# A change to a kernel

A Trainium2 kernel in raw Bass. Each change is traced through the code before it is run; then its result is given, and at the end why.

## The inputs

From the reference program:

~~~python
kernel_name = 'mk_early_fusion_d1_tok_img1024_r4_550f61'
~~~

The reference program's inputs, by name, type and shape:

~~~text
x: float32 [16, 3, 256, 256]
txt: float32 [16, 128, 256]
L0_tok_scharr: float32 [2, 1, 3, 3]
L0_attn_qkv_w: float32 [768, 256]
L0_attn_qkv_b: float32 [768]
L0_attn_proj_w: float32 [256, 256]
L0_attn_proj_b: float32 [256]
L0_ffn_gate_w: float32 [8, 256]
L0_ffn_gate_b: float32 [8]
L0_ffn_w1: float32 [8, 256, 352]
L0_ffn_b1: float32 [8, 352]
L0_ffn_w3: float32 [8, 256, 352]
L0_ffn_b3: float32 [8, 352]
L0_ffn_w2: float32 [8, 352, 256]
L0_ffn_b2: float32 [8, 256]
L0_ffn_sw1: float32 [256, 352]
L0_ffn_sb1: float32 [352]
L0_ffn_sw3: float32 [256, 352]
L0_ffn_sb3: float32 [352]
L0_ffn_sw2: float32 [352, 256]
L0_ffn_sb2: float32 [256]
~~~

## The kernel

This version passes the check below. Parts that the changes do not touch are left out, as marked.

~~~python
from contextlib import ExitStack
import concourse.bass as bass
from concourse import mybir
F32 = mybir.dt.float32
F16 = mybir.dt.float16
U32 = mybir.dt.uint32
I32 = mybir.dt.int32
ALU = mybir.AluOpType
ACT = mybir.ActivationFunctionType
AX = mybir.AxisListType.X
P = 128
IMG = 256
C = 256
KC = C // P
# ... lines 15 to 20 left out
HID = 352
HC = 3
HLAST = HID - 2 * P
TW = 2 * P
TILES_PER = 4
# ... lines 26 to 30 left out
BLK = 8
# ... lines 32 to 36 left out
def need(eng, sem, value):
    if not (isinstance(value, int) and value <= 0):
        eng.wait_ge(sem, value)
def program(nc, x, txt, scharr, qkv_w, qkv_b, proj_w, proj_b, gate_w, gate_b, w1, b1, w3, b3, w2, b2,
# ... lines 41 to 43 left out
    E = w1.shape[0]
    EA = E + 1
# ... lines 46 to 48 left out
    NT = tile_count(B * N, E)
    NW = KC * HID
    xs_d = nc.dram_tensor("xs_scratch", (E * REGION, C), F32, kind="Internal").ap()
    ys_d = nc.dram_tensor("ys_scratch", (NT * TW, C), F32, kind="Internal").ap()
# ... lines 53 to 55 left out
    with ExitStack() as ctx:
# ... lines 57 to 59 left out
        before = sb("before", [P, E, E])
# ... lines 61 to 64 left out
        bias1 = sb("bias1", [P, HC, EA])
        bias3 = sb("bias3", [P, HC, EA])
# ... lines 67 to 75 left out
        tile_no = sb("tile_no", [1, NT])
# ... lines 77 to 82 left out
        tile_red = sb("tile_red", [1, 4, NT])
        tile_tab = sb("tile_tab", [1, 2, NT], I32)
        w1_h = sb("w1_h", [P, EA, KC, HID], F16)
        w1_l = sb("w1_l", [P, EA, KC, HID], F16)
        w3_h = sb("w3_h", [P, EA, KC, HID], F16)
        w3_l = sb("w3_l", [P, EA, KC, HID], F16)
        w2_h = sb("w2_h", [P, EA, HC, C], F16)
        w2_l = sb("w2_l", [P, EA, HC, C], F16)
        with ExitStack() as pa:
            def sa(name, shape, dt=F32):
                return pa.enter_context(nc.sbuf_tensor(name, shape, dt))
            stage = sa("stage", [P, 2 * NW + HC * C])
            nat = stage[:, 0:8 * C].rearrange("p (j c) -> p j c", c=C)
# ... lines 96 to 149 left out
            rows_b1 = flat[0:EA, 8 * P:11 * P].rearrange("p (c n) -> p c n", c=HC)
            rows_b3 = flat[0:EA, 11 * P:14 * P].rearrange("p (c n) -> p c n", c=HC)
# ... lines 152 to 155 left out
            h1 = sa("h1", [P, T, C])
            xn2 = sa("xn2", [P, 2, T, C])
            x2 = sa("x2", [P, 2, KC, N], F16)
            lgs = sa("lgs", [P, T, E])
            rmax = sa("rmax", [P, T])
            rex = sa("rex", [P, T, E])
            rsum = sa("rsum", [P, T])
            rinv = sa("rinv", [P, T])
            score = sa("score", [P, T, E])
            biased = sa("biased", [P, T, E])
            cmp1 = sa("cmp1", [P, T, E, E])
            cmp2 = sa("cmp2", [P, T, E, E])
            rank = sa("rank", [P, T, E])
            pick = sa("pick", [P, T, 2, E])
            pickw = sa("pickw", [P, T, 2, E])
            chosen = sa("chosen", [P, T, E], F16)
            chosen_n = sa("chosen_n", [P, E])
            slot = sa("slot", [P, T, E])
            slot_f = sa("slot_f", [P, T, 2])
            idx = sa("idx", [P, T, 2], U32)
        with ExitStack() as pe_:
            def se(name, shape, dt=F32):
                return pe_.enter_context(nc.sbuf_tensor(name, shape, dt))
            x2c = se("x2c", [P, 2, 2, KC, N], F16)
            h1c = se("h1c", [P, 2, T, C])
            u3 = se("u3", [P, 2, N])
            yg = se("yg", [P, 2, T, 2, C])
            acc = se("acc", [P, 2, T, C])
            hT_h = se("hT_h", [P, 2, HC, N], F16)
            hT_l = se("hT_l", [P, 2, HC, N], F16)
            tile_cmp = se("tile_cmp", [1, NT, E])
            tile_mul = se("tile_mul", [1, NT, E])
            moved = se("moved", [P, E, B * T, 2])
            b2b = se("b2b", [P, E, C])
            xg = se("xg", [P, 2, 2, C])
            xe_h = se("xe_h", [P, 2, KC, TW], F16)
            xe_l = se("xe_l", [P, 2, KC, TW], F16)
            yo = se("yo", [P, 2, 2, C])
# ... lines 194 to 199 stand in the diff
            "bias_done", "filt_done", "chain", "w_in", "w_hi", "w_lo",
            "x_in", "txt_in", "gsum", "gsum0", "gray", "gray_hi", "gray_lo", "gray_z", "gray_st", "strip", "conv", "edge", "hp", "var1", "rst1", "xn1", "xT", "xTh", "xTl",
            "qk", "q_bias", "q_rows", "vps", "vaug", "q_hi", "k_hi", "q_lo", "k_lo", "smax", "mx", "mxT", "av_half", "aug", "st", "exp", "av",
            "vz", "nwt1", "nwt2", "nws1", "nws2", "nmr1", "nmr2", "lnv1", "lnv2", "lnd", "rd", "aof", "aoh", "aol", "pj", "h1", "var2", "rst2", "xn2", "xT2", "x2h", "x2l",
            "lg", "lgs", "rexp", "chosen", "pos", "rt", "pp", "idx", "h1s", "h1_out", "x2_out", "scat",
            "stat1", "stat2",
            "total", "padidx", "padsc", "tab", "tabc",
            "xg0", "xg1", "xT3", "xeh", "xel", "up", "u3", "prod", "silu", "hl", "yps", "yo", "st0", "st1",
            "cx0", "cx1", "ch0", "ch1", "idxc", "g0", "g1", "cup", "cu3", "cprod", "csilu", "chl", "cyps", "gated", "bgated",
            "cacc", "cfirst", "cdone", "co0", "co1",
            "ex", "eh", "eup", "eu3", "eprod", "esilu", "ehl", "eyps", "eacc", "egated", "est")}
        N_CONST, N_CONST2 = 5, 8
        EARLY = 2
        TOT = N + T * E
        LATE = B - EARLY
        def mm3(out_ap, lh, ll, rh, rl, start, stop):
            nc.tensor.matmul(out_ap, lh, rh, start=start, stop=False)
            nc.tensor.matmul(out_ap, lh, rl, start=False, stop=False)
            return nc.tensor.matmul(out_ap, ll, rh, start=False, stop=stop)
        def row(v):
            return v.rearrange("(a n) -> a n", a=1)
        def rows_of(c):
            return P if c < HC - 1 else HLAST
        def bank_tiles(k):
# ... lines 224 to 229 stand in the diff
        def images(eng, body):
            for i in range(B):
                body(i, i % 2, i >= 1, i >= 2, i >= 3, i == B - 1)
        def after_next(i):
            return not (isinstance(i, int) and i + 2 >= B)
        def groups(eng, count, body, per=2, value=None):
            def group(j, end, size=per):
                seen = {}
                def read(at):
                    if at not in seen:
                        seen[at] = value(j + at)
                    return seen[at]
                for k in range(size):
                    body(j + k, k % 2, end and k == size - 1, *([lambda d, k=k: read(k + d)] if value else []))
            whole = (count - 1) // per
            group(0, False)
            with eng.Fori(1, whole) as u:
                group(per * u, False)
            group(per * whole, True, count - per * whole)
        def in_slot(n, par):
            return 8 * n + 8 * (2 - par)
        @block.sync
        def _(sp):
            def load_x(n):
                need(sp, s["gray_lo"], n)
                for f in range(2):
                    sp.dma_start(xin[:, f], x_r[n, f]).then_inc(s["x_in"], 16)
            def load_txt(n):
                need(sp, s["hp"], n)
                need(sp, s["xn1"], n)
                sp.dma_start(h[:, 2, :], txt[n]).then_inc(s["txt_in"], 16)
            def gray_out(n):
                sp.wait_ge(s["gray_lo"], n + 1)
                for a in range(2):
                    sp.dma_start(gray_d[a, 1:IMG + 1, :].rearrange("(f p) w -> p f w", p=P), gray_hl[:, a]).then_inc(s["gray_st"], 16)
            def strips(n):
                sp.wait_ge(s["gray_st"], 64 + 32 * n + 32)
                need(sp, s["conv"], 2 * n)
                for a in range(2):
                    for dx in range(3):
                        line = gray_d[a, 0:DXR, dx:dx + IMG]
                        src = bass.AP(tensor=line.tensor, offset=line.offset, ap=[line.ap[0], [32 * (IMG + 2), BLK], [1, IMG]])
                        sp.dma_start(strip[DXR * dx:DXR * (dx + 1), a], src).then_inc(s["strip"], 16)
            load_x(0)
            sp.wait_ge(s["q_rows"], 1)
            for part in (0, 32):
                sp.dma_start(bias_f[part:part + 1, :], row(qkv_b[0:C])).then_inc(s["consts_f"], 16)
            sp.dma_start(filt[:, :, :].rearrange("p j n -> p (j n)"), scharr.rearrange("a b c d -> b (a c d)").to_broadcast([P, 18])).then_inc(s["consts_f"], 16)
            for dst, src in ((sel, k_sel), (own_dx, k_own_dx)):
                sp.dma_start(dst[:], src).then_inc(s["consts_f"], 16)
            sp.wait_ge(s["gray_z"], 1)
            for a in range(2):
                sp.dma_start(gray_d[a, 0:1, :], gray_hl[0:1, a, 0, :]).then_inc(s["gray_st"], 16)
                sp.dma_start(gray_d[a, IMG + 1:IMG + 4, :], gray_hl[0:3, a, 0, :]).then_inc(s["gray_st"], 16)
            sp.dma_start(nat[:, 0:6, :], qkv_w.rearrange("(j p) c -> p j c", p=P)).then_inc(s["nat_in"], 16)
            sp.dma_start(ident[:], k_ident).then_inc(s["nat_in"], 16)
            sp.dma_start(nat[:, 6:8, :], proj_w.rearrange("(j p) c -> p j c", p=P)).then_inc(s["nat_in"], 16)
            sp.dma_start(gate_n[:, :], gate_w).then_inc(s["nat_in"], 16)
            sp.dma_start(rows_qb[:, :], qkv_b.rearrange("(j p) -> j p", p=P)).then_inc(s["nat_in"], 16)
            sp.wait_ge(s["pads"], 2)
            for dst, be, bs in ((rows_b1, b1, sb1), (rows_b3, b3, sb3)):
                f = dst[:, :, :].rearrange("e c p -> e (c p)")
                sp.dma_start(f[0:E, 0:HID], be).then_inc(s["rb_in"], 16)
                sp.dma_start(f[E:EA, 0:HID], row(bs)).then_inc(s["rb_in"], 16)
            gray_out(0)
            strips(0)
            load_txt(0)
            for dst, src in ((parity, k_parity), (mask_a, k_mask_a), (mask_t, k_mask_t)):
                sp.dma_start(dst[:], src).then_inc(s["consts"], 16)
            load_x(1)
            for dst, src in ((aug_k, k_aug_k), (mx, k_turn_c)):
                sp.dma_start(dst[:], src).then_inc(s["consts"], 16)
            for dst, src in ((bv, row(qkv_b[2 * C:3 * C])), (pb, row(proj_b)), (sb2b, row(sb2)), (gb, row(gate_b))):
                sp.dma_start(dst[:, :], src.to_broadcast([P, src.shape[1]])).then_inc(s["consts2"], 16)
            for dst, src in ((before, k_before), (tri, k_tri), (ebase, k_ebase), (tile_no, k_tile)):
                sp.dma_start(dst[:], src).then_inc(s["consts2"], 16)
            sp.wait_ge(s["strip"], 96)
            gray_out(1)
            load_x(2)
# ... lines 309 to 317 stand in the diff
                                 (d[0:HLAST, 2 * NW + 2 * C:2 * NW + 3 * C], a2[2 * P:])):
                    sp.dma_start(dst, src).then_inc(s["w_in"], 16)
            def store_h1(n):
                need(sp, s["h1s"], n + 1)
                sp.dma_start(h1_d[n], h1[:, :, :]).then_inc(s["h1_out"], 16)
            def store_x2(n):
                need(sp, s["x2l"], n + 1)
                sp.dma_start(x2_d[n], x2[:, :, :, :]).then_inc(s["x2_out"], 16)
            sp.wait_ge(s["setup_t"], 1)
            stage_in(E, 0)
            stage_in(0, 1)
            def body(i, par, back1, back2, back3, last):
                if i + 2 < B:
                    gray_out(i + 2)
                if i + 3 < B:
                    load_x(i + 3)
                if i + 2 < B:
                    strips(i + 2)
                if back2:
                    store_x2(i - 2)
                if i + 2 < B:
# ... lines 339 to 348 stand in the diff
            images(sp, body)
            sp.wait_ge(s["conv"], 2 * B)
            sp.wait_ge(s["h1_out"], 16 * EARLY)
            for n in range(EARLY):
                sp.dma_start(h1c[:, n], h1_d[n]).then_inc(s["eh"], 16)
            store_x2(B - 2)
            store_x2(B - 1)
            def rows(dram, r):
                return dram[bass.ds(r, TW), :].rearrange("(t p) d -> p t d", p=P)
            sp.wait_ge(s["total"], 1)
            sp.wait_ge(s["padidx"], 1)
            for e in range(E):
                behind = sp.value_load(pad_row[0:1, e:e + 1], min_val=0, max_val=E * REGION - TW)
                sp.dma_start(rows(xs_d, behind), zrow[:, :].rearrange("p (a c) -> p a c", a=1).to_broadcast([P, 2, C])).then_inc(s["padsc"], 16)
            sp.wait_ge(s["scat"], 96 * B)
            sp.wait_ge(s["padsc"], 16 * E)
            sp.wait_ge(s["tab"], 1)
            def load_tile(j, par, used):
                need(sp, s["xT3"], used)
                first = sp.value_load(tile_tab[0:1, 1, bass.ds(j, 1)], min_val=0, max_val=E * REGION - TW)
                sp.dma_start(xg[:, par], rows(xs_d, first)).then_inc(s[f"xg{par}"], 16)
            load_tile(0, 0, 0)
            load_tile(1, 1, 0)
# ... lines 372 to 380 stand in the diff
                sp.dma_start(x2c[:, par], x2_d[image_of(n)]).then_inc(s[f"cx{par}"], 16)
            def load_h1(n, par):
                need(sp, s["cacc"], 3 * n - 3)
                sp.dma_start(h1c[:, par], h1_d[image_of(n)]).then_inc(s[f"ch{par}"], 16)
            def image_of(m):
                return m + EARLY if not isinstance(m, int) or m < LATE else m - LATE
            sp.wait_ge(s["x2_out"], 16 * B)
            sp.wait_ge(s["h1_out"], 16 * B)
            sp.wait_ge(s["est"], 16 * EARLY)
            sp.wait_ge(s["eup"], 6 * EARLY)
            for m in range(2):
                load_x2(m, m)
                load_h1(m, m)
            def send(m, par):
                sp.wait_ge(s["cdone"], m + 1)
                sp.dma_start(out_r[image_of(m)], acc[:, par]).then_inc(s[f"co{par}"], 16)
            def body_c(m, par, last):
                if not isinstance(m, int) or m + 2 < LATE:
                    load_x2(m + 2, par)
                load_h1(m + 2, par)
                send(m, par)
            groups(sp, LATE, body_c)
            for m in range(LATE, B):
                send(m, m % 2)
            sp.wait_ge(s["co0"], 16 * (B // 2))
            sp.wait_ge(s["co1"], 16 * (B // 2))
        @block.tensor
        def _(pe):
            pe.wait_ge(s["nat_in"], 80)
            pe.wait_ge(s["rb_in"], 64)
            def turn(slot, in_, n):
                return nc.tensor.transpose(ps[:, slot // 4, P * (slot % 4):P * (slot % 4) + n], in_, ident[0:n, 0:n])
            for j in range(8):
                for k in range(KC):
                    turn(j * KC + k, nat[:, j, k * P:(k + 1) * P], P)
            for k in range(KC):
                turn(16 + k, gate_n[:, k * P:(k + 1) * P], E)
            turn(18, rows_qb[:, :], 6)
            for c in range(HC):
                turn(20 + c, rows_b1[:, c, :], EA)
                last = turn(24 + c, rows_b3[:, c, :], EA)
# ... lines 422 to 436 left out
            def turn_rows(src, sem, free=None):
                for k in range(KC):
                    if k == 1 and free is not None:
                        pe.wait_ge(s["h1"], free)
                    for t in range(T):
                        last = nc.tensor.transpose(ps[:, FB + k, t * P:(t + 1) * P], src[:, t, k * P:(k + 1) * P], ident[:, :])
# ... lines 443 to 634 left out
                smax(i, 3)
                attention(i, 2)
                masks_and_turn(i, 3)
                if not back1:
                    lows(1, 0)
                    conv(2, 0)
                elif not last:
                    pe.wait_ge(s["q_lo"], 4 * i + 6)
                if i + 2 < B:
                    conv(i + 2, 1)
                scores(i, 3)
                if i + 2 < B:
                    pe.wait_ge(s["edge"], 2 * i + 6)
                if not last:
                    pe.wait_ge(s["k_lo"], 2 * i + 3)
                else:
                    pe.wait_ge(s["h1"], 2 * i)
                if back1:
                    front_x2(i - 1)
            def early_up(k):
                c = k % HC
                m = rows_of(c)
                if c == 0:
                    pe.wait_ge(s["ex"], 16 * EARLY)
                need(pe, s["eprod"], k - 1)
                for j, (wh, wl) in enumerate(((w3_h, w3_l), (w1_h, w1_l))):
                    for kc in range(KC):
                        last = mm3(ps[0:m, 2 * (k % 2) + j, 0:N], wh[:, E, kc, c * P:c * P + m], wl[:, E, kc, c * P:c * P + m],
                                   x2c[:, k // HC, 0, kc, :], x2c[:, k // HC, 1, kc, :], kc == 0, kc == KC - 1)
                    last.then_inc(s["eup"], 1)
            def early_down(n, t):
                d = T * n + t
                if t == 0:
                    pe.wait_ge(s["ehl"], HC * n + HC)
                need(pe, s["eacc"], d - 1)
                for c in range(HC):
                    m = rows_of(c)
                    r = slice(t * P, (t + 1) * P)
                    last = mm3(ps[:, 4 + d % 2, 0:C], hT_h[0:m, n, c, r], hT_l[0:m, n, c, r], w2_h[0:m, E, c, :], w2_l[0:m, E, c, :], c == 0, c == HC - 1)
# ... lines 674 to 680 stand in the diff
            pe.wait_ge(s["pp"], B - 2)
            gate(B - 2)
            pe.wait_ge(s["lgs"], B - 1)
            project(B - 1, range(T))
            early_up(1)
            early_up(2)
            pe.wait_ge(s["h1"], 2 * B)
            position(B - 2)
            early_up(3)
            pe.wait_ge(s["pp"], B - 1)
            front_x2(B - 1)
            early_up(4)
            pe.wait_ge(s["x2l"], B)
            gate(B - 1)
            early_up(5)
            pe.wait_ge(s["lgs"], B)
            position(B - 1)
            pe.wait_ge(s["pp"], B)
            nc.tensor.matmul(ps[:, FB + 1, TOT:TOT + E], tri[:, 1, :], counts[:, :], start=True, stop=True).then_inc(s["total"], 1)
            for n in range(EARLY):
                for t in range(T):
                    early_down(n, t)
            pe.wait_ge(s["tab"], 1)
            pe.wait_ge(s["eprod"], HC * EARLY)
            pe.wait_ge(s["eacc"], T * EARLY)
            def turn_tile(n, par, nth):
                pe.wait_ge(s[f"xg{par}"], nth)
                need(pe, s["xel"], n - 1)
                for t in range(2):
                    for k in range(KC):
                        last = nc.tensor.transpose(ps[:, 6 + par, k * TW + t * P:k * TW + (t + 1) * P], xg[:, par, t, k * P:(k + 1) * P], ident[:, :])
                last.then_inc(s["xT3"], 1)
            def up(n, par, c, e, xh, xl, width, names):
                m = rows_of(c)
                need(pe, s[names["prod"]], 3 * n + c - 1)
                o = (par + c) % 2
                for j, (wh, wl) in enumerate(((w3_h, w3_l), (w1_h, w1_l))):
                    for k in range(KC):
                        wv = [a[:, e, k, c * P:c * P + m] if isinstance(e, int) else
                              a[:, bass.ds(e, 1), k, c * P:c * P + m].rearrange("p a n -> p (a n)") for a in (wh, wl)]
                        last = mm3(ps[0:m, 2 * o + j, 0:width], wv[0], wv[1], xh[:, k, :], xl[:, k, :], k == 0, k == KC - 1)
                    last.then_inc(s[names["up"]], 1)
            def down(n, par, t, e, names):
                for c in range(HC):
                    m = rows_of(c)
                    r = slice(t * P, (t + 1) * P)
                    wv = [a[0:m, e, c, :] if isinstance(e, int) else
                          a[0:m, bass.ds(e, 1), c, :].rearrange("p a n -> p (a n)") for a in (w2_h, w2_l)]
                    last = mm3(ps[:, 4 + t, 0:C], hT_h[0:m, par, c, r], hT_l[0:m, par, c, r], wv[0], wv[1], c == 0, c == HC - 1)
                last.then_inc(s[names["yps"]], 1)
            def expert(j):
                return pe.value_load(tile_tab[0:1, 0, bass.ds(j, 1)], min_val=0, max_val=E - 1)
            NB = dict(prod="prod", up="up", yps="yps")
            turn_tile(0, 0, 16)
# ... lines 735 to 745 stand in the diff
                    turn_tile(j + 2, par, in_slot(j + 2, par))
                e = expert_of(0)
                pe.wait_ge(s["hl"], 3 * j + 3)
                need(pe, s["yo"], 2 * j - 1)
                down(j, par, 0, e, NB)
                if not last:
                    for c in range(1, HC):
                        up(j + 1, 1 - par, c, e1, xe_h[:, 1 - par], xe_l[:, 1 - par], TW, NB)
                need(pe, s["yo"], 2 * j)
                down(j, par, 1, e, NB)
            groups(pe, NT, body_b, TILES_PER, expert)
            NC = dict(prod="cprod", up="cup", yps="cyps")
            pe.wait_ge(s["yo"], 2 * NT)
            pe.wait_ge(s["prod"], 3 * NT)
            pe.wait_ge(s["cx0"], 16)
            for c in range(HC):
                up(0, 0, c, E, x2c[:, 0, 0], x2c[:, 0, 1], N, NC)
            def body_c(n, par, last):
                if not last:
                    pe.wait_ge(s[f"cx{1 - par}"], in_slot(n + 1, 1 - par))
                for t in range(T):
                    if not last:
                        up(n + 1, 1 - par, t, E, x2c[:, 1 - par, 0], x2c[:, 1 - par, 1], N, NC)
                    if t == 0:
                        pe.wait_ge(s["chl"], 3 * n + 3)
                    need(pe, s["cacc"], 3 * n + t - 2)
                    down(n, par, t, E, NC)
            groups(pe, LATE, body_c)
        @block.scalar
        def _(act):
            nc.scalar.preload_act_table_set("natural_log_exp_and_others")
            def gray_high(n):
                act.wait_ge(s["gray"], n + 1)
                act.wait_ge(s["gray_st"], 64 + 32 * n)
                nc.scalar.copy(gray_hl[:, 0, :, 1:IMG + 1], gray).then_inc(s["gray_hi"], 1)
            gray_high(0)
            act.wait_ge(s["nat_in"], 80)
            act.wait_ge(s["ones"], 1)
            nc.scalar.copy(ident_h[:, :], ident[:, :]).then_inc(s["ident_h"], 1)
            act.wait_ge(s["setup_t"], 1)
            for j in range(8):
                for k in range(KC):
                    at = j * KC + k
                    dst = qkvT_h[:, k, j * P:(j + 1) * P] if j < 6 else projT_h[:, k, (j - 6) * P:(j - 5) * P]
                    nc.scalar.mul(dst, ps[:, at // 4, P * (at % 4):P * (at % 4 + 1)], SCALE if j < 2 else 1.0)
            nc.scalar.copy(gateT_h[:, :, :], ps[:, 4, 0:KC * P].rearrange("p (k n) -> p k n", k=KC)[:, :, 0:E]).then_inc(s["setup_h"], 1)
            nc.scalar.copy(bias1[:, :, :], ps[:, 5, 0:HC * P].rearrange("p (c n) -> p c n", c=HC)[:, :, 0:EA]).then_inc(s["bias_done"], 1)
            nc.scalar.copy(bias3[:, :, :], ps[:, 6, 0:HC * P].rearrange("p (c n) -> p c n", c=HC)[:, :, 0:EA]).then_inc(s["bias_done"], 1)
# ... lines 794 to 803 left out
            def norm_rows(n, k, src, dst, done):
                act.wait_ge(s["nmr" + str(k + 1)], n + 1)
                for t in range(T):
                    last = nc.scalar.activation(dst[:, t, :], src[:, t, :], ACT.Identity, scale=nwt[:, k, t:t + 1], bias=nmr[:, k, t:t + 1])
# ... lines 808 to 904 left out
            def early_bias(k):
                c = k % HC
                m = rows_of(c)
                act.wait_ge(s["eup"], 2 * k + 1)
                need(act, s["eprod"], k - 1)
                nc.scalar.activation(u3[0:m, k % 2, :], ps[0:m, 2 * (k % 2), 0:N], ACT.Identity, bias=bias3[0:m, c, E:E + 1]).then_inc(s["eu3"], 1)
            def early_silu(k):
                n, c = k // HC, k % HC
                m = rows_of(c)
                act.wait_ge(s["eprod"], k + 1)
                nc.scalar.activation(hT_h[0:m, n, c, :], prd_e[0:m, k, :], ACT.Silu)
                nc.scalar.activation(prd_e[0:m, k, :], prd_e[0:m, k, :], ACT.Silu).then_inc(s["esilu"], 1)
# ... lines 917 to 927 left out
            for k in range(HC * EARLY):
                early_silu(k)
            act.wait_ge(s["ehl"], HC * EARLY)
            act.wait_ge(s["eyps"], T * EARLY)
            act.wait_ge(s["tab"], 1)
            def up_bias(n, par, c, e, width, nm):
# ... lines 934 to 937 left out
                bias = bias3[0:m, c, e:e + 1] if isinstance(e, int) else bias3[0:m, c, bass.ds(e, 1)]
# ... lines 939 to 950 left out
            def up_all(n, par, e, width, nm, next_high=None):
# ... lines 952 to 954 left out
                for c in range(1, HC):
                    up_bias(n, par, c, e, width, nm)
                    up_silu(n, par, c - 1, width, nm)
                up_silu(n, par, HC - 1, width, nm)
# ... lines 959 to 966 left out
            def body_b(j, par, last, expert_of):
                if not last:
                    one_tile(j + 1, 1 - par, expert_of(1), None if isinstance(j, int) and j + 2 >= NT else (j + 2, par))
            groups(act, NT, body_b, TILES_PER, expert)
            act.wait_ge(s["hl"], 3 * NT)
# ... lines 972 to 976 left out
            groups(act, LATE, body_c)
        @block.vector
        def _(dve):
# ... lines 980 to 1139 left out
            def route_choice(n):
# ... lines 1141 to 1150 left out
                then(nc.vector.tensor_reduce(wts[:, bass.ds(n * T, T), :] if not isinstance(n, int) else wts[:, n * T:(n + 1) * T, :],
# ... lines 1152 to 1169 left out
            def places(n):
# ... lines 1171 to 1173 left out
                then(nc.vector.tensor_copy(place[:, bass.ds(n * T, T), :] if not isinstance(n, int) else place[:, n * T:(n + 1) * T, :],
# ... lines 1175 to 1238 left out
            def early_times(k):
                c = k % HC
                m = rows_of(c)
                dve.wait_ge(s["eup"], 2 * k + 2)
                dve.wait_ge(s["eu3"], k + 1)
                nc.vector.scalar_tensor_tensor(prd_e[0:m, k, :], ps[0:m, 2 * (k % 2) + 1, 0:N], bias1[0:m, c, E:E + 1], u3[0:m, k % 2, :],
                                               ALU.add, ALU.mult).then_inc(s["eprod"], 1)
            def early_low(k):
                n, c = k // HC, k % HC
                m = rows_of(c)
                dve.wait_ge(s["esilu"], k + 1)
                nc.vector.tensor_tensor(hT_l[0:m, n, c, :], prd_e[0:m, k, :], hT_h[0:m, n, c, :], ALU.subtract).then_inc(s["ehl"], 1)
            def early_sum(n, t):
                dve.wait_ge(s["eyps"], T * n + t + 1)
                if n == 0 and t == 0:
                    dve.wait_ge(s["eh"], 16 * EARLY)
                nc.vector.tensor_tensor(acc[:, n, t, :], ps[:, 4 + (T * n + t) % 2, 0:C], h1c[:, n, t, :], ALU.add).then_inc(s["eacc"], 1)
# ... lines 1256 to 1285 left out
            for k in range(HC):
# ... lines 1287 to 1294 left out
            wide = [1, NT, E]
# ... lines 1296 to 1311 left out
            for k in range(HC, HC * EARLY):
# ... lines 1313 to 1316 left out
            def times(n, par, c, e, width, nm):
# ... lines 1318 to 1322 left out
                bias = bias1[0:m, c, e:e + 1] if isinstance(e, int) else bias1[0:m, c, bass.ds(e, 1)]
# ... lines 1324 to 1335 left out
            def tile_out(n, par, t, e):
                dve.wait_ge(s["yps"], 2 * n + t + 1)
                if t == 0 and not (isinstance(n, int) and n < 2):
# ... lines 1339 to 1345 left out
            e0 = expert(0)
            for c in range(HC):
                times(0, 0, c, e0, TW, "")
                hidden_low(0, 0, c, TW, "")
            def body_b(j, par, last, expert_of):
                if not last:
                    e1 = expert_of(1)
                    times(j + 1, 1 - par, 0, e1, TW, "")
                    if not (isinstance(j, int) and j + 2 >= NT):
# ... lines 1355 to 1357 left out
                if not last:
                    hidden_low(j + 1, 1 - par, 0, TW, "")
                    times(j + 1, 1 - par, 1, e1, TW, "")
                    times(j + 1, 1 - par, 2, e1, TW, "")
# ... lines 1362 to 1371 left out
            groups(dve, NT, body_b, TILES_PER, expert)
            def image_of(m):
                return m + EARLY if not isinstance(m, int) or m < LATE else m - LATE
            def fetch_idx(n, par):
                if not (isinstance(n, int) and n < 2):
                    dve.wait_ge(s[f"g{par}"], 6 * in_slot(n - 2, par))
                i = image_of(n)
                nc.vector.tensor_copy(idxc[:, par], dest[:, i * T:(i + 1) * T, :] if isinstance(i, int) else dest[:, bass.ds(i * T, T), :]
# ... lines 1380 to 1382 left out
            dve.wait_ge(s["silu"], 3 * NT)
            dve.wait_ge(s["est"], 16 * EARLY)
            for c in range(HC):
                times(0, 0, c, E, N, "c")
                hidden_low(0, 0, c, N, "c")
            def body_c(n, par, last):
                for t in range(T):
# ... lines 1390 to 1392 left out
                    if t == 0:
                        dve.wait_ge(s[f"ch{par}"], in_slot(n, par))
                        if not (isinstance(n, int) and n < 2):
# ... lines 1396 to 1401 left out
                if not isinstance(n, int) or n + 2 < B:
                    fetch_idx(n + 2, par)
            def combine(n, par, base):
                dve.wait_ge(s[f"g{par}"], 6 * in_slot(n, par))
                i = image_of(n)
                for k in range(2):
                    for t in range(T):
                        w = wts[:, i * T + t:i * T + t + 1, k] if isinstance(i, int) else wts[:, bass.ds(i * T + t, 1), k]
# ... lines 1410 to 1414 left out
            groups(dve, LATE, body_c)
# ... lines 1416 to 1420 left out
        def _(pool):
# ... lines 1422 to 1424 left out
                return nc.gpsimd.tensor_tensor(one_p[:, gates[-1]:gates[-1] + 1], zero[:, :], zero[:, :], ALU.add)
            nc.gpsimd.memset(v_pad[:, :, :, :], 0.0).then_inc(s["vz"], 1)
            pool.wait_ge(s["ones"], 1)
            def to_gray(n):
                pool.wait_ge(s["x_in"], 32 * n + 32)
                gate()
                nc.gpsimd.tensor_scalar(gray, gray, GRAY_R, None, ALU.mult)
                nc.gpsimd.tensor_scalar(xin[:, :, 2], xin[:, :, 2], GRAY_B, None, ALU.mult).then_inc(s["gsum"], 1)
                pool.wait_ge(s["gsum"], 2 * n - 1)
                nc.gpsimd.tensor_tensor(gray, gray, xin[:, :, 1], ALU.add).then_inc(s["gsum"], 1)
                pool.wait_ge(s["gsum"], 2 * n)
                nc.gpsimd.tensor_tensor(gray, gray, xin[:, :, 2], ALU.add).then_inc(s["gray"], 1)
            def plus_bias(n, par):
                pool.wait_ge(s["edge"], 2 * n + 2)
                pool.wait_ge(s["txt_in"], 16 * n + 16)
                need(pool, s["h1"], 2 * n - 2)
                nc.gpsimd.tensor_tensor(hp[:, par], h[:, :, :], pb[:, :].rearrange("p (a c) -> p a c", a=1).to_broadcast([P, T, C]),
                                        ALU.add).then_inc(s["hp"], 1)
            def shared_bias(n):
                pool.wait_ge(s["xn2"], n + 1)
                nc.gpsimd.tensor_tensor(h1[:, :, :], h1[:, :, :], sb2b[:, :].rearrange("p (a c) -> p a c", a=1).to_broadcast([P, T, C]),
                                        ALU.add).then_inc(s["h1s"], 1)
            def ao_low(n, ch):
                pool.wait_ge(s["aoh"], 2 * n + ch + 1)
                need(pool, s["pj"], 2 * n)
                nc.gpsimd.tensor_tensor(aoT_l[:, ch, :], aof[:, :], aoT_h[:, ch, :], ALU.subtract).then_inc(s["aol"], 1)
            def gray_low(n):
                pool.wait_ge(s["gray_hi"], n + 1)
                nc.gpsimd.tensor_tensor(gray_hl[:, 1, :, 1:IMG + 1], gray, gray_hl[:, 0, :, 1:IMG + 1], ALU.subtract).then_inc(s["gray_lo"], 1)
            def scatter(n, par):
                pool.wait_ge(s["idx"], (PP_ + 1) * (n + 1))
                gate()
                for t in range(T):
                    for k in range(2):
                        nc.gpsimd.indirect_dma_start(out=xs_d, out_offset=bass.IndirectOffsetOnAxis(ap=idx[:, t, k:k + 1], axis=0),
                                                     in_=xn2[:, par, t, :], in_offset=None).then_inc(s["scat"], 16)
            def weights_in(e):
                a1, a3, a2 = (sw1, sw3, sw2) if e == E else (w1[e], w3[e], w2[e])
                for hi, src in ((w1_h[:, e], a1.rearrange("(k p) n -> p k n", p=P)), (w3_h[:, e], a3.rearrange("(k p) n -> p k n", p=P)),
# ... lines 1464 to 1470 stand in the diff
                    for w_h, w_l, at in ((w1_h, w1_l, 0), (w3_h, w3_l, NW)):
                        nc.gpsimd.tensor_tensor(w_l[:, e], d[:, at:at + NW].rearrange("p (k n) -> p k n", k=KC), w_h[:, e], ALU.subtract
                                                ).then_inc(s["w_lo"], 1)
                else:
                    nc.gpsimd.tensor_tensor(w2_l[:, e, 0:2], d[:, 2 * NW:2 * NW + 2 * C].rearrange("p (k n) -> p k n", k=2), w2_h[:, e, 0:2], ALU.subtract
                                            ).then_inc(s["w_lo"], 1)
                    nc.gpsimd.tensor_tensor(w2_l[0:HLAST, e, 2], d[0:HLAST, 2 * NW + 2 * C:2 * NW + 3 * C], w2_h[0:HLAST, e, 2], ALU.subtract
                                            ).then_inc(s["w_lo"], 1)
            PP_ = 4
            def body(i, par, back1, back2, back3, last):
                if not back1:
                    to_gray(2)
                if back1:
                    ao_low(i - 1, 1)
                if i + 2 < B:
                    gray_low(i + 2)
                if back3:
                    scatter(i - 3, 1 - par)
                if not last:
                    plus_bias(i + 1, 1 - par)
# ... lines 1491 to 1504 stand in the diff
            pool.wait_ge(s["setup_t"], 1)
            weights_in(E)
            pool.wait_ge(s["consts2"], 16 * N_CONST2)
            pool.wait_ge(s["consts"], 16 * N_CONST)
            plus_bias(0, 0)
            weights_split(E, 0, 0)
            weights_split(E, 0, 1)
            weights_in(0)
            images(pool, body)
            ao_low(B - 1, 1)
            scatter(B - 3, (B - 3) % 2)
            scatter(B - 2, (B - 2) % 2)
            scatter(B - 1, (B - 1) % 2)
            shared_bias(B - 1)
            for n in range(EARLY):
                pool.wait_ge(s["eacc"], T * n + T)
                gate().then_inc(s["egated"], 1)
# ... lines 1522 to 1533 stand in the diff
                pool.wait_ge(s["idxc"], n + 1)
                need(pool, s["cdone"], n - 1)
                need(pool, s["gated"], n)
                gate().then_inc(s["gated"], 1)
                for t in range(T):
                    for k in range(2):
                        nc.gpsimd.indirect_dma_start(out=yg[:, par, t, k, :], out_offset=None, in_=ys_d,
                                                     in_offset=bass.IndirectOffsetOnAxis(ap=idxc[:, par, t, k:k + 1], axis=0)
                                                     ).then_inc(s[f"g{par}"], 16)
            gather(0, 0)
            def body_c(n, par, last):
                if not last:
                    gather(n + 1, 1 - par)
            groups(pool, B, body_c)
_INS = ['x', 'txt', 'L0_tok_scharr', 'L0_attn_qkv_w', 'L0_attn_qkv_b', 'L0_attn_proj_w', 'L0_attn_proj_b',
        'L0_ffn_gate_w', 'L0_ffn_gate_b', 'L0_ffn_w1', 'L0_ffn_b1', 'L0_ffn_w3', 'L0_ffn_b3', 'L0_ffn_w2', 'L0_ffn_b2',
        'L0_ffn_sw1', 'L0_ffn_sb1', 'L0_ffn_sw3', 'L0_ffn_sb3', 'L0_ffn_sw2', 'L0_ffn_sb2']
def shape_constants(B, T, E):
    import numpy as np
    heads, window, p = HEADS, WINDOW, P
    i = np.arange(p)
    eye = np.eye(p, dtype=np.float32)
    sel = np.zeros((p, 3, 32), np.float32)
    own_dx = np.zeros((p, 3), np.float32)
    for dx in range(3):
        own_dx[DXR * dx:DXR * (dx + 1), dx] = 1
        for dy in range(3):
            for y in range(32):
                sel[DXR * dx + y + dy, dy, y] = 1
    base = 2.0 ** (-2.0 ** (-(np.log2(heads) - 3)))
    slopes = (np.float64(base) ** np.arange(1, heads + 1, dtype=np.float32)).astype(np.float32).astype(np.float64)
    off = -30000.0
    n = i[:, None]
    m = i[None, :] + HALF * (n // HALF) - window
    ok = (m <= n) & (n - m < window)
    ok = np.stack([ok & (m >= 0), ok], axis=1)
    mask_a = np.where(ok[:, None], slopes[None, :, None, None] * (m - n)[:, None, None, :], off).astype(np.float16)
    m = i[:, None]
# ... lines 1572 to 1597 left out
    before = np.broadcast_to((np.arange(E)[None, :] < np.arange(E)[:, None]).astype(np.float32), (p, E, E)).copy()
# ... lines 1599 to 1623 left out
~~~

## The check

Each version is built for the chip and then run in the instruction-level simulator with its race detector on. The run must end, and the outputs must be finite and agree with the reference within bounds. A version can fail by a data race, a semaphore race, a deadlock, NaN or inf, wrong values, a read of memory that it has not written, or a refusal by the build. The simulator fills memory that was never written with NaN and refuses most reads of bytes that still belong to an earlier tile.

## Change 1, to the kernel above

~~~diff
--- before.py
+++ after.py
@@ -194,6 +194,7 @@
             idxc = se("idxc", [P, 2, T, 2], U32)
             prd = se("prd", [P, 2, N])
             hs = se("hs", [P, 2, N])
+            stage_b = se("stage_b", [P, 3, 2 * NW + HC * C])
             prd_e = yg[:, :, :, :, :].rearrange("p a t k c -> p (a t k c)").rearrange("p (j n) -> p j n", n=N)
         s = {n: ctx.enter_context(nc.semaphore(n)) for n in (
             "consts", "consts2", "consts_f", "nat_in", "rb_in", "pads", "ones", "ident_h", "setup_t", "setup_h", "setup_l",
@@ -224,6 +225,8 @@
             return ps[:, FB + k, :].rearrange("p (t d) -> p t d", t=2) if k == 0 else ps[:, FB + 1:FB + 2, 0:C]
         def own_half(v):
             return bass.AP(tensor=v.tensor, offset=v.offset, ap=[v.ap[0], v.ap[1], [4 * HD, HEADS // 2], [3 * HD, 2], [1, HD]])
+        def stage_of(e):
+            return stage if e in (E, 0) else stage_b[:, (e - 1) % 3]
         block = ctx.enter_context(nc.Block())
         x_r = x.rearrange("b c (f p) w -> b f p c w", p=P)
         out_r = out.rearrange("b (t p) d -> b p t d", p=P)
@@ -309,9 +312,9 @@
             strips(1)
             load_txt(1)
             def stage_in(e, nth):
-                need(sp, s["w_lo"], 4 * nth)
+                need(sp, s["w_lo"], 4 * nth if e in (E, 0) else 4 * (e - 2) + 4 if e > 3 else 0)
                 a1, a3, a2 = (sw1, sw3, sw2) if e == E else (w1[e], w3[e], w2[e])
-                d = stage
+                d = stage_of(e)
                 for dst, src in ((d[:, 0:NW].rearrange("p (k n) -> p k n", k=KC), a1.rearrange("(k p) n -> p k n", p=P)),
                                  (d[:, NW:2 * NW].rearrange("p (k n) -> p k n", k=KC), a3.rearrange("(k p) n -> p k n", p=P)),
                                  (d[:, 2 * NW:2 * NW + 2 * C].rearrange("p (k n) -> p k n", k=2), a2[0:2 * P].rearrange("(k p) n -> p k n", p=P)),
@@ -339,10 +342,8 @@
                     load_txt(i + 2)
                 if back1:
                     store_h1(i - 1)
-                if i + 1 < E:
-                    stage_in(i + 1, i + 2)
                 if i == B - 2:
-                    sp.wait_ge(s["w_lo"], 4 * EA)
+                    sp.wait_ge(s["w_lo"], 8)
                     sp.wait_ge(s["x2_out"], 16 * EARLY)
                     for n in range(EARLY):
                         sp.dma_start(x2c[:, n], x2_d[n]).then_inc(s["ex"], 16)
@@ -372,9 +373,13 @@
             store_h1(B - 1)
             for e in range(E):
                 sp.dma_start(b2b[:, e, :], b2[e:e + 1, :].to_broadcast([P, C])).then_inc(s["tabc"], 16)
+            for e in range(1, 4):
+                stage_in(e, e + 1)
             def body_b(j, par, last):
                 if not (isinstance(j, int) and j + 2 >= NT):
                     load_tile(j + 2, par, j + 1)
+                if isinstance(j, int) and 1 <= j <= 3:
+                    stage_in(j + 3, j + 4)
             groups(sp, NT, body_b, TILES_PER)
             def load_x2(n, par):
                 need(sp, s["cup"], 6 * n - 6)
@@ -674,7 +679,7 @@
                 last.then_inc(s["eyps"], 1)
             images(pe, body)
             attention(B - 1, 3)
-            pe.wait_ge(s["w_lo"], 4 * EA)
+            pe.wait_ge(s["w_lo"], 4)
             pe.wait_ge(s["x2l"], B - 1)
             position(B - 3)
             early_up(0)
@@ -735,11 +740,13 @@
             turn_tile(1, 1, 16)
             pe.wait_ge(s["xel"], 1)
             e0 = expert(0)
+            pe.wait_ge(s["w_lo"], 4 * e0 + 8)
             for c in range(HC):
                 up(0, 0, c, e0, xe_h[:, 0], xe_l[:, 0], TW, NB)
             def body_b(j, par, last, expert_of):
                 if not last:
                     e1 = expert_of(1)
+                    pe.wait_ge(s["w_lo"], 4 * e1 + 8)
                     pe.wait_ge(s["xel"], j + 2)
                     up(j + 1, 1 - par, 0, e1, xe_h[:, 1 - par], xe_l[:, 1 - par], TW, NB)
                 if not (isinstance(j, int) and j + 2 >= NT):
@@ -1464,7 +1471,7 @@
                                 (w2_h[:, e, 0:2], a2[0:2 * P].rearrange("(k p) n -> p k n", p=P)), (w2_h[0:HLAST, e, 2], a2[2 * P:])):
                     pool.dma_start(hi, src).then_inc(s["w_hi"], 16)
             def weights_split(e, nth, half):
-                d = stage
+                d = stage_of(e)
                 if half == 0:
                     pool.wait_ge(s["w_in"], 64 * (nth + 1))
                     pool.wait_ge(s["w_hi"], 64 * (nth + 1))
@@ -1491,14 +1498,14 @@
                 if i + 3 < B:
                     to_gray(i + 3)
                 ao_low(i, 0)
-                if i < E:
-                    weights_split(i, i + 1, 0)
+                if i == 0:
+                    weights_split(0, 1, 0)
                 if back1:
                     shared_bias(i - 1)
-                if i < E:
-                    weights_split(i, i + 1, 1)
-                    if i + 1 < E:
-                        weights_in(i + 1)
+                if i == 0:
+                    weights_split(0, 1, 1)
+                if i + 1 < E:
+                    weights_in(i + 1)
             gray_low(0)
             to_gray(1)
             gray_low(1)
@@ -1522,12 +1529,29 @@
                 pool.wait_ge(s["egated"], n + 1)
                 pool.dma_start(h1_d[n], acc[:, n]).then_inc(s["est"], 16)
             pool.wait_ge(s["tab"], 1)
+            def weights_late(e):
+                for half in range(2):
+                    weights_split(e, e + 1, half)
+            weights_late(1)
+            weights_late(2)
             def body_b(j, par, last):
                 pool.wait_ge(s["yo"], 2 * j + 2)
                 need(pool, s["bgated"], j)
                 gate().then_inc(s["bgated"], 1)
                 pool.dma_start(ys_d[bass.ds(j * TW, TW), :].rearrange("(t p) d -> p t d", p=P), yo[:, par]).then_inc(s[f"st{par}"], 16)
-            groups(pool, NT, body_b)
+                if isinstance(j, int) and j < 4:
+                    weights_late(j + 3)
+                    if j == 1:
+                        pool.wait_ge(s["w_lo"], 4 * 4 + 8)
+                        d, e = stage_of(E - 1), E - 1
+                        for dst, src in ((d[:, 0:NW].rearrange("p (k n) -> p k n", k=KC), w1[e].rearrange("(k p) n -> p k n", p=P)),
+                                         (d[:, NW:2 * NW].rearrange("p (k n) -> p k n", k=KC), w3[e].rearrange("(k p) n -> p k n", p=P)),
+                                         (d[:, 2 * NW:2 * NW + 2 * C].rearrange("p (k n) -> p k n", k=2), w2[e][0:2 * P].rearrange("(k p) n -> p k n", p=P)),
+                                         (d[0:HLAST, 2 * NW + 2 * C:2 * NW + 3 * C], w2[e][2 * P:])):
+                            pool.dma_start(dst, src).then_inc(s["w_in"], 16)
+                    if j == 3:
+                        weights_late(E - 1)
+            groups(pool, NT, body_b, TILES_PER)
             pool.wait_ge(s["st0"], 16 * ((NT + 1) // 2))
             pool.wait_ge(s["st1"], 16 * (NT // 2))
             def gather(n, par):
~~~

### Trace

1. The hunks in order:
 - `stage_b` [P, 3, 2*NW + HC*C] is added at the end of the `pe_` buffers.
 - `stage_of(e)` picks `stage` for E and 0, else `stage_b[:, (e-1)%3]`.
 - `stage_in` gets a new `w_lo` threshold and destination.
 - The sync image body loses `stage_in(i+1, i+2)`, and its `w_lo` wait drops from 4*EA to 8.
 - Sync issues `stage_in` for 1..3 before the tile loop and for 4..6 at j = 1..3.
 - PE's wait before `early_up` drops to 4, and PE gains waits at 4*e+8.
 - Pool splits only expert 0 in the images, while `weights_in(i+1)` still runs in images 0..6.
 - Pool splits 1..7 late, issues expert E-1's staging itself, and its `groups` call gets TILES_PER.

2. Sizes. NW = 2*352 = 704, so one staging slice is 2*704 + 3*256 = 2176 floats, 8704 bytes. Three slices take 26112 bytes per partition. The persistent weight arrays take 4*9*2*352*2 + 2*9*3*256*2 = 78336 bytes. The scatter wait `96 * B` gives T = 3, so N = 384. The printed `pe_` buffers before the change come to roughly 76 KB, and with the growth about 102 KB. Together that is about 181 KB of roughly 208 KiB, but the left-out persistent buffers prevent a total. No refusal can be shown.

3. Which E fits? Pool runs `weights_late(j + 3)` for j = 0..3, that is 3, 4, 5, 6, then `weights_late(E - 1)`. With 1 and 2 before, each expert is split once if E = 8, EA = 9. Each split raises `w_lo` by 4: E gives 4, 0 gives 8, expert e gives 4e+8. PE's `4 * e1 + 8` matches.

4. Is the old `stage` free when `x2c` overlays it? `stage` now serves only E and 0. Sync waits `w_lo` >= 8 before the x2c loads, which covers both splits. PE's `early_up` reads only index E, whose low parts exist at 4. The high part of E is covered because the split waits `w_hi` first. This closes.

5. Reuse of `stage_b`. Expert 4 goes to slice 0 and needs `w_lo` >= 4*2+4 = 12, which is split(1). Expert 5 needs 16, split(2); expert 6 needs 20, split(3). Expert 7 goes to slice 6%3 = 0, after pool waits 24, split(4). Every overwrite of a slice waits for its reader. Closed.

6. Can the tile phase hang? Before its loop pool has split 1 and 2, so `w_lo` = 16. PE at j = 0 needs expert(1), at most 1 when no expert is skipped, before `down(0)`. After `yo` of tile j, pool splits j+3. PE at j then needs at most expert j+1, already split. Sync at j = 1 waits 12 and `xT3` 2, both reachable. At j = 2 sync waits 16; at j = 3 it waits 20, given by pool at j = 0. No cycle appears in this case; a skipped expert depends on routing that is not printed.

7. Does `w_in` identify the batch a split reads? `stage_in(e, nth)` issues four DMAs, each +16 on `w_in`, 64 per batch. E and 0 were serialised: `stage_in(0, 1)` needs `w_lo` 4. After both, `w_in` = 128. Now sync issues:
 `for e in range(1, 4): stage_in(e, e + 1)`
 with `need(sp, s["w_lo"], ... if e > 3 else 0)`, so no wait at all for 1, 2, 3. Twelve DMAs are in flight on one semaphore, able to bring it from 128 to 320.

8. Pool's `weights_late(1)` calls `weights_split(1, 2, half)`, whose half 0 waits `w_in` >= 64*3 = 192. That needs 64 more increments, but 192 are on their way. The Trainium skill's DMA page says completion on one issuing engine is not FIFO, and that two DMAs sharing one semaphore can fill each other's count, so a threshold may pass before the earlier data has landed. So part of expert 2's or 3's increments can satisfy 192 while expert 1's slice is incomplete. Does anything order them? `w_hi` is another semaphore on other DMAs and says nothing of the staging. The question does not close.

9. The same test for `w_hi`. The removed shape had `weights_in(i + 1)` behind `weights_split(i, ...)`, whose wait on `w_hi` drained earlier batches. Now images 0..6 issue `weights_in` of 1..7 with no `w_hi` wait after the split of 0. `weights_late(1)` waits 192 while up to 576 can arrive. Elapsed time makes them likely complete. This is a second place where one threshold stands below the total of several batches.

10. A third place. At j == 1 pool issues expert 7's four DMAs on `w_in`. At j = 2 `weights_late(5)` waits 64*7 = 448, meant for E, 0..5. Sync issues 5 and 6 when its own conditions hold. Expert 7's batch, from another queue, and expert 6's can both add to the count. The threshold can be met without all of batch 5.

11. Contrast with the kernel's own practice: in-flight tile loads use `xg0`/`xg1`, image loads `cx0`/`cx1`, stores `st0`/`st1`, and `strips(1)` follows `sp.wait_ge(s["strip"], 96)`. Those keep one batch per counter in flight; the new code does not.

12. Overlap of `stage_b` with `pa` buffers: `store_h1(B - 1)` is issued just before the stage loads with no completion wait between. Whether `h1` shares bytes with `stage_b` depends on left-out allocations, so it stays undecided.

13. Weighing. The slice accounting and the wake-up chain hold. The certain fault on every schedule is in the counters: `w_in` at 192 can be met by increments of experts 1, 2 or 3. A data race on `stage_b` is its consequence, since pool's read is ordered only through that ambiguous wait. The forecast is a report on the semaphore wait, with a data-race report as the nearest alternative.

Verdict before the run: it fails with a semaphore race (chance of passing: 6 in 100).

### Result

The version failed with a semaphore race.

~~~text
SemaphoreRace: Pool (I-24372) waits for semaphore $114 w_in >= 192, which can be met by SP (I-590) (incremented it to 144), SP (I-591) (incremented it to 160), SP (I-592) (incremented it to 176), SP (I-593) (incremented it to 192) and also by SP (I-598) (incremented it to 272), SP (I-599) (incremented it to 288), SP (I-600) (incremented it to 304), SP (I-601) (incremented it to 320): on hardware the wait may pass after either.
~~~

## Trying a fix

Steps 7 and 8 found it: Pool's `w_in` >= 192 can be met by I-590 to I-593, which reach 192, or I-598 to I-601, which reach 320. Step 10 names the twin at 448. Each slice needs its own count; the patch also orders the `w_hi` batches.

~~~diff
--- before.py
+++ after.py
@@ -204,5 +204,5 @@
             "vz", "nwt1", "nwt2", "nws1", "nws2", "nmr1", "nmr2", "lnv1", "lnv2", "lnd", "rd", "aof", "aoh", "aol", "pj", "h1", "var2", "rst2", "xn2", "xT2", "x2h", "x2l",
             "lg", "lgs", "rexp", "chosen", "pos", "rt", "pp", "idx", "h1s", "h1_out", "x2_out", "scat",
-            "stat1", "stat2",
+            "stat1", "stat2", "wb0", "wb1", "wb2",
             "total", "padidx", "padsc", "tab", "tabc",
             "xg0", "xg1", "xT3", "xeh", "xel", "up", "u3", "prod", "silu", "hl", "yps", "yo", "st0", "st1",
@@ -228,4 +228,8 @@
         def stage_of(e):
             return stage if e in (E, 0) else stage_b[:, (e - 1) % 3]
+        def staged(e):
+            if e in (E, 0):
+                return s["w_in"], 64 if e == E else 128
+            return s[f"wb{(e - 1) % 3}"], 64 * ((e - 1) // 3 + 1)
         block = ctx.enter_context(nc.Block())
         x_r = x.rearrange("b c (f p) w -> b f p c w", p=P)
@@ -320,5 +324,5 @@
                                  (d[:, 2 * NW:2 * NW + 2 * C].rearrange("p (k n) -> p k n", k=2), a2[0:2 * P].rearrange("(k p) n -> p k n", p=P)),
                                  (d[0:HLAST, 2 * NW + 2 * C:2 * NW + 3 * C], a2[2 * P:])):
-                    sp.dma_start(dst, src).then_inc(s["w_in"], 16)
+                    sp.dma_start(dst, src).then_inc(staged(e)[0], 16)
             def store_h1(n):
                 need(sp, s["h1s"], n + 1)
@@ -374,4 +378,6 @@
             for e in range(E):
                 sp.dma_start(b2b[:, e, :], b2[e:e + 1, :].to_broadcast([P, C])).then_inc(s["tabc"], 16)
+            sp.wait_ge(s["h1_out"], 16 * B)
+            sp.wait_ge(s["x2_out"], 16 * B)
             for e in range(1, 4):
                 stage_in(e, e + 1)
@@ -1474,5 +1480,5 @@
                 d = stage_of(e)
                 if half == 0:
-                    pool.wait_ge(s["w_in"], 64 * (nth + 1))
+                    pool.wait_ge(*staged(e))
                     pool.wait_ge(s["w_hi"], 64 * (nth + 1))
                     for w_h, w_l, at in ((w1_h, w1_l, 0), (w3_h, w3_l, NW)):
@@ -1506,4 +1512,5 @@
                     weights_split(0, 1, 1)
                 if i + 1 < E:
+                    pool.wait_ge(s["w_hi"], 64 * (i + 2))
                     weights_in(i + 1)
             gray_low(0)
@@ -1549,5 +1556,5 @@
                                          (d[:, 2 * NW:2 * NW + 2 * C].rearrange("p (k n) -> p k n", k=2), w2[e][0:2 * P].rearrange("(k p) n -> p k n", p=P)),
                                          (d[0:HLAST, 2 * NW + 2 * C:2 * NW + 3 * C], w2[e][2 * P:])):
-                            pool.dma_start(dst, src).then_inc(s["w_in"], 16)
+                            pool.dma_start(dst, src).then_inc(staged(e)[0], 16)
                     if j == 3:
                         weights_late(E - 1)
~~~

Each slice's next batch is issued after the split that waited for the previous one, so `wb0`, `wb1` and `wb2` have one meaning per threshold. `weights_in(i + 1)` now follows batch i. The added `h1_out` and `x2_out` waits order the last stores before `stage_b` is filled, the point step 12 left open. Risks are three more semaphores, and a data race with a left-out buffer under `stage_b` that the first fault hid. Passing is more likely than not. Chance of passing: 76 in 100.

The patched version stopped with an error in the simulator.

~~~text
RuntimeError: Attempt to update semaphore #189 wb0 in software dma but it must start at 0 and instead its value is 128
~~~

### A second try, on top of the first

The run shows no semaphore race on the first try's path up to this stop; its cause stands, but its patch fell short on expert 7. The new message says that `wb0` holds 128 when a software DMA first updates it, and must hold 0. The 128 is two batches of four increments of 16, which sync issued for experts 1 and 4. `staged(e)` then gave `wb0` a third user: at `j == 1` Pool issues the staging of `E - 1`, expert 7, whose slice is also 0. The Trainium skill's DMA page likewise asks for a dedicated semaphore that is 0 at first use. Pool's batch therefore needs its own count, with 64 as threshold. Experts 5 and 6 come from sync alone, so `wb1` and `wb2` stay as they are.

~~~diff
--- before.py
+++ after.py
@@ -204,5 +204,5 @@
             "vz", "nwt1", "nwt2", "nws1", "nws2", "nmr1", "nmr2", "lnv1", "lnv2", "lnd", "rd", "aof", "aoh", "aol", "pj", "h1", "var2", "rst2", "xn2", "xT2", "x2h", "x2l",
             "lg", "lgs", "rexp", "chosen", "pos", "rt", "pp", "idx", "h1s", "h1_out", "x2_out", "scat",
-            "stat1", "stat2", "wb0", "wb1", "wb2",
+            "stat1", "stat2", "wb0", "wb1", "wb2", "wb3",
             "total", "padidx", "padsc", "tab", "tabc",
             "xg0", "xg1", "xT3", "xeh", "xel", "up", "u3", "prod", "silu", "hl", "yps", "yo", "st0", "st1",
@@ -231,4 +231,6 @@
             if e in (E, 0):
                 return s["w_in"], 64 if e == E else 128
+            if e == E - 1:
+                return s["wb3"], 64
             return s[f"wb{(e - 1) % 3}"], 64 * ((e - 1) // 3 + 1)
         block = ctx.enter_context(nc.Block())
~~~

`wb3` is 0 when Pool issues expert 7's four DMAs, and only they raise it, so its 64 means that batch alone. Slice 0 is free by then, because Pool has waited for `w_lo` >= 24 after the split of expert 4. One more semaphore is needed, and the first try's three were accepted by the build. What remains is a late fault in the tile or combine phase that this stop kept out of sight; passing is likely. Chance of passing: 85 in 100.

The patched version passed the check.

The run confirms the per-slice counters and `wb3` in the simulator; it was not run on a chip. The patch cures the fault and keeps the three-slice prefetch. The `w_hi` wait gives up overlap of weight batches. The `h1_out` and `x2_out` waits give up overlap of stores with staging and guess at left-out allocations. The second fault was not the patch's: the change already put Pool's DMAs on the nonzero `w_in`.

## Why change 1 failed

The rule: one semaphore may not count several unordered batches that can still be in flight at the wait, if a threshold short of their total is meant to identify one of them. An increment that a wait does not count is safe if it is ordered after the wait, or after the increments that the wait counts. The batches of experts 2 and 3 were ordered after neither. The Trainium skill's DMA page states it for the chip, where Pool may subtract from an incomplete slice. The old `need(sp, s["w_lo"], 4 * nth)` kept one staging batch in flight.

A second rule showed next: a semaphore must be 0 when a software DMA first raises it.

The trace in hindsight. The forecast was right, by the real cause. Steps 7 and 8 decided it, and they hold.

Of step 9, this fits the printed code: after the split of 0, batches 1 to 7 go out without a `w_hi` wait. The message does not name `w_hi`, and the patched version adds a wait there.

Step 10 saw that expert 7 shares `w_in` with the others, which the patched version ends. It missed that Pool's software DMA may not begin on a semaphore that already holds a count. The semaphore race stopped the run before that could show.

Steps 2 and 6 leaned on left-out allocations or routing. The patched version keeps that code, so the build's space and the simulated run are settled for these inputs only. Step 12 stays undecided: the added waits order the stores before the staging, but no run shows that they were needed.

To carry over. When a change prefetches several DMA batches that used to be loaded one at a time, check for every wait that each later batch on the same semaphore is ordered after the wait or after the batches that the wait counts. Separate buffers do not give that order: use separate counters, as `wb0` to `wb3` do, or order the batches, as the added `w_hi` wait does. A batch moved to Pool's software DMA needs a counter that is still 0 when a software DMA first raises it.
